# A change to a kernel

A Trainium2 kernel in raw Bass. Each change is traced through the code before it is run; then its result is given, and at the end why.

## The inputs

From the reference program:

~~~python
kernel_name = 'mk_decoder_preln_d2_seqx_r8_41af83'
~~~

The reference program's inputs, by name, type and shape:

~~~text
x: float32 [16, 128, 256]
ctx_2048: float32 [16, 128, 256]
L0_attn_Wq: float32 [256, 256]
L0_attn_Wk: float32 [256, 256]
L0_attn_Wv: float32 [256, 256]
L0_attn_Wo: float32 [256, 256]
L0_xattn_Wq: float32 [256, 256]
L0_xattn_Wk: float32 [256, 256]
L0_xattn_Wv: float32 [256, 256]
L0_ffn_weight: float32 [256, 256]
L1_attn_Wq: float32 [256, 256]
L1_attn_Wk: float32 [256, 256]
L1_attn_Wv: float32 [256, 256]
L1_attn_Wo: float32 [256, 256]
L1_attn_Wg1: float32 [256, 16]
L1_attn_Wg2: float32 [16, 256]
L1_attn_norm_weight: float32 [256]
L1_xattn_ssm_kernel: float32 [16, 256]
L1_xattn_D: float32 [16]
L1_ffn_norm1_w: float32 [256]
L1_ffn_norm2_w: float32 [256]
L1_ffn_wq: float32 [256, 2048]
L1_ffn_wk: float32 [256, 512]
L1_ffn_wv: float32 [256, 512]
L1_ffn_wo: float32 [2048, 256]
L1_ffn_gate_w: float32 [256, 8]
L1_ffn_w1: float32 [8, 256, 512]
L1_ffn_w3: float32 [8, 256, 512]
L1_ffn_w2: float32 [8, 512, 256]
~~~

## The kernel

This version passes the check below. Parts that the changes do not touch are left out, as marked.

~~~python
from contextlib import ExitStack
import numpy as np
import concourse.bass as bass
from concourse import mybir
F32 = mybir.dt.float32
BF16 = mybir.dt.bfloat16
I32 = mybir.dt.int32
ALU = mybir.AluOpType
ACT = mybir.ActivationFunctionType
AX = mybir.AxisListType
P = 128
B = 16
D = 256
C = D // P
# ... lines 15 to 18 left out
        self.par = n % 2
        self.i = n if base is None else base + n
    def back(self, k):
        return At(self.base, self.n - k, self.count)
    def past(self, k):
        return self.base is not None or self.n >= k
# ... lines 25 to 27 left out
def upto(at, back=0, per=1, more=0):
    assert at.base is not None or (at.n + 1 - back) * per + more > 0
    return (at.i + (1 - back)) * per + more
# ... lines 31 to 33 left out
def upto_half(at):
    return 16 * (at.n // 2 + 1) if at.base is None else at.i * 8 + (16 - 8 * at.par)
def steps(eng, emit, lead, lag, count=B, first=None):
    first = first or (lag + 3) // 2 * 2
    last = first + (count - lead - first) // 2 * 2
# ... lines 39 to 45 left out
class Names:
    def __init__(self, nc, ctx, tag):
        self.nc, self.ctx, self.tag, self.sems = nc, ctx, tag, []
    def sb(self, name, shape, dt=F32):
        return self.ctx.enter_context(self.nc.sbuf_tensor(f"{self.tag}.{name}", shape, dt))
    def ps(self, name, shape, dt=F32):
        return self.ctx.enter_context(self.nc.psum_tensor(f"{self.tag}.{name}", shape, dt))
# ... lines 53 to 55 left out
def rsqrt_seed(nc, y, x):
    return nc.vector.tensor_scalar(y.bitcast(I32), x.bitcast(I32), -0.5, float(0x5F3759DF), ALU.mult, ALU.add)
# ... lines 58 to 65 left out
        last = nc.gpsimd.tensor_tensor(y, y, t, ALU.mult)
        pool.drain()
    return last
X_PARTS = (0, 1, 4, 16)
class Global:
    pass
def allocate(nc, ctx, h):
# ... lines 73 to 75 left out
    g.ctxT = m.sb("ctxT", [P, C, B * P])
    g.ident = m.sb("ident", [P, P])
    g.ident_bf = m.sb("ident_bf", [P, P], BF16)
    g.minus_half = m.sb("minus_half", [P, 1])
    early = m.sb("early", [P, 12288])
# ... lines 81 to 83 left out
    at = 0
    g.ca_wqk, at = cut(at, C, 2 * D)
    g.ca_wv, at = cut(at, C, D)
    g.ca_wo, at = cut(at, C, D)
    g.xa_wq, at = cut(at, C, D)
    g.xa_wk, at = cut(at, C, D)
    g.xa_wv, at = cut(at, C, D)
    g.ql_w, at = cut(at, C, D)
    g.la_wqk, at = cut(at, C, 2 * D)
    g.la_wv, at = cut(at, C, D)
    g.la_wo, at = cut(at, C, D)
    g.la_wg1, at = cut(at, C, 16)
    g.la_wg2, at = early[0:16, at:at + D], at + D
    g.la_norm, at = early[:, at:at + C], at + C
    g.la_decay, at = cut(at, 16, P)
    g.la_cos, at = early[:, at:at + 8], at + 8
    g.la_sin, at = cut(at, 2, 8)
    assert at <= 12288
    at = 2048
    g.ga_wq, at = cut(at, C, 2048)
    g.ga_wk, at = cut(at, C, 512)
    g.ga_wv, at = cut(at, C, 512)
    g.ga_wo, at = cut(at, 16, D)
    assert at <= 12288
    g.early, g.late = early, late
    g.hid = g.ctxT[:].rearrange("p c n -> p (c n)").rearrange("p (b d) -> p b d", b=B)
    g.spare = m.sb("spare", [P, 8192])
    g.cv_row = early[0:16, 11904:11904 + 3 * P - 1]
    g.cv_skip = early[0:16, 11903 + 3 * P:11904 + 3 * P]
# ... lines 113 to 121 stand in the diff
    g.ga_norm, g.mo_norm = m.sb("ga_norm", [P, C]), m.sb("mo_norm", [P, C])
    g.ga_cosT, g.ga_sinT = m.sb("ga_cosT", [P, P]), m.sb("ga_sinT", [P, P])
    g.ga_hidden = m.sb("ga_hidden", [P, P])
    g.quad = m.sb("quad", [P, 4])
    g.pair = m.sb("pair", [P, 2])
    g.x_loaded = [m.sem(f"x_loaded{k}") for k in range(len(X_PARTS) - 1)]
    (g.ident_loaded, g.consts_loaded, g.ca_loaded, g.xa_loaded, g.la_loaded, g.ctx_loaded, g.ga_loaded,
     g.mo_loaded, g.fill) = map(m.sem, (
        "ident_loaded", "consts_loaded", "ca_loaded", "xa_loaded", "la_loaded", "ctx_loaded", "ga_loaded",
        "mo_loaded", "fill"))
    g.const_loads, g.ca_loads, g.xa_loads, g.la_loads = 1, 4, 4, 10
    g.ga_loads, g.mo_loads = 9, 3
    g.m = m
    return g
def fill_v(nc, pool, vd):
# ... lines 137 to 142 stand in the diff
        def _(sp):
            for k in range(len(X_PARTS) - 1):
                part = slice(X_PARTS[k], X_PARTS[k + 1])
                sp.dma_start(g.x[:, part, :], h["x"][:, part, :]).then_inc(g.x_loaded[k], 16)
        @block.scalar
        def _(act):
            act.dma_start(g.ident[:], h["ident"]).then_inc(g.ident_loaded, 16)
# ... lines 150 to 154 left out
        def _(pool):
            nc.gpsimd.memset(g.minus_half[:], -0.5).then_inc(g.fill, 1)
            fill_v(nc, pool, g.vd0)
            pool.wait_ge(g.ident_loaded, 16)
            nc.gpsimd.tensor_copy(g.ident_bf[:], g.ident[:]).then_inc(g.fill, 1)
def layer_norm_stats(nc, m, x_b, par, eps_var_ready):
    dve = nc.vector
    nc.vector.bn_stats(m.stats[:, par, :], x_b)
    dve.drain()
    nc.vector.bn_aggr(m.mv[:, par, 0:2], m.stats[:, par, :])
    dve.drain()
    nc.vector.tensor_scalar(m.mv[:, par, 2:3], m.mv[:, par, 1:2], LN_EPS, None, ALU.add).then_inc(eps_var_ready, 1)
def layer_norm_apply(nc, m, out, x_b, par):
    return nc.vector.tensor_scalar(out, x_b, m.mv[:, par, 0:1], m.rstd[:, par, 0:1], ALU.subtract, ALU.mult)
def channel_attention(nc, g):
    with ExitStack() as ctx:
        m = Names(nc, ctx, "ca")
        xn = m.sb("xn", [P, 2, D])
        m.stats, m.mv, m.rstd = m.sb("stats", [P, 2, 6]), m.sb("mv", [P, 2, 3]), m.sb("rstd", [P, 2, 1])
        xnT = m.sb("xnT", [P, 2, C, P])
# ... lines 175 to 180 left out
        turn = m.ps("turn", [P, 512])
        pqk = m.ps("pqk", [P, 2 * D])
        pv = m.ps("pv", [P, 512])
        psc = m.ps("psc", [P, C, D])
        pmix = m.ps("pmix", [P, C, D])
        pout = m.ps("pout", [P, 512])
        (var_ready, rstd_ready, xn_ready, turned, xnT_ready, qk_done, qk_ready, vT_done, vT_ready, scores_done,
         max_ready, w_ready, wo_ready, mix_done, mix_ready, out_done, x_added) = map(m.sem, (
            "var_ready", "rstd_ready", "xn_ready", "turned", "xnT_ready", "qk_done", "qk_ready", "vT_done",
            "vT_ready", "scores_done", "max_ready", "w_ready", "wo_ready", "mix_done", "mix_ready", "out_done",
            "x_added"))
        g.finished = m.sems
        scale = 8 ** -0.5
        block = ctx.enter_context(nc.Block())
        @block.sync
        def _(sp):
            h = g.h
            sp.dma_start(g.quad[:], h["quad"]).then_inc(g.consts_loaded, 16)
            sp.dma_start(g.xa_wq, h["xa_wq"]).then_inc(g.xa_loaded, 16)
            sp.dma_start(g.xa_wk, h["xa_wk"]).then_inc(g.xa_loaded, 16)
            sp.dma_start(g.xa_wv, h["xa_wv"]).then_inc(g.xa_loaded, 16)
            sp.dma_start(g.ql_w, h["ql_w"]).then_inc(g.xa_loaded, 16)
            for name, to in (("la_wqk", g.la_wqk), ("la_wv", g.la_wv), ("la_wo", g.la_wo), ("la_wg1", g.la_wg1),
                             ("la_wg2", g.la_wg2), ("la_norm", g.la_norm), ("la_decay", g.la_decay), ("la_cos", g.la_cos),
                             ("la_sin", g.la_sin), ("pair", g.pair[:])):
                sp.dma_start(to, h[name]).then_inc(g.la_loaded, 16)
            sp.dma_start(g.ctxT[:], h["ctxR"]).then_inc(g.ctx_loaded, 16)
        @block.gpsimd
# ... lines 209 to 216 stand in the diff
                    if b.past(2):
                        pool.wait_ge(xn_ready, upto(b, back=2))
                    nc.gpsimd.tensor_tensor(m.rstd[:, b.par, :], m.mv[:, b.par, 2:3], g.minus_half[:],
                                            ALU.pow).then_inc(rstd_ready, 1)
            steps(pool, step, 2, 2)
        @block.vector
        def _(dve):
            def step(s):
                b = s.back(2)
                if b.on:
                    dve.wait_ge(out_done, upto(b))
                    nc.vector.tensor_tensor(g.x[:, b.i, :], pout[:, 0:D], g.x[:, b.i, :], ALU.add).then_inc(x_added, 1)
                b = s.back(1)
                if b.on:
                    dve.wait_ge(scores_done, upto(b))
                    nc.vector.tensor_reduce(negmax[:, b.par, :], psc[:], AX.X, ALU.max)
                    dve.drain()
                    nc.vector.tensor_scalar(negmax[:, b.par, :], negmax[:, b.par, :], -scale, None,
                                            ALU.mult).then_inc(max_ready, 1)
                b = s.back(-1)
                if b.on:
                    dve.wait_ge(rstd_ready, upto(b))
                    if b.past(2):
                        dve.wait_ge(turned, upto(b, back=2))
                    layer_norm_apply(nc, m, xn[:, b.par, :], g.x[:, b.i, :], b.par).then_inc(xn_ready, 1)
# ... lines 242 to 255 left out
                if b.on:
                    if b.past(2):
                        dve.wait_ge(xn_ready, upto(b, back=2))
                    layer_norm_stats(nc, m, g.x[:, b.i, :], b.par, var_ready)
                if s.on:
# ... lines 261 to 263 left out
                    nc.vector.tensor_copy(vT[:, s.par, :, :], pv[:, 0:D]).then_inc(vT_ready, 1)
            steps(dve, step, 2, 2)
        @block.scalar
        def _(act):
            def step(s):
                if s.on:
                    act.wait_ge(turned, upto(s))
                    if s.past(2):
                        act.wait_ge(vT_done, upto(s, back=2))
                    nc.scalar.activation(xnT[:, s.par, :, :], turn[:, 0:D], ACT.Copy).then_inc(xnT_ready, 1)
                b = s.back(1)
                if b.on:
# ... lines 276 to 278 left out
                    for c in range(C):
                        last = nc.scalar.activation(w[:, b.par, c, :], psc[:, c, :], ACT.Exp, bias=negmax[:, b.par, c:c + 1],
                                                    scale=scale, accum_out=rowsum[:, b.par, c:c + 1])
                    last.then_inc(w_ready, 1)
                if s.on:
                    act.wait_ge(qk_done, upto(s))
                    if s.past(2):
                        act.wait_ge(scores_done, upto(s, back=2))
                    nc.scalar.activation(qk[:, s.par, :], pqk[:], ACT.Copy).then_inc(qk_ready, 1)
                if b.on:
# ... lines 289 to 291 left out
                    nc.scalar.activation(mix[:, b.par, :, :], pmix[:], ACT.Copy).then_inc(mix_ready, 1)
            steps(act, step, 0, 2)
        @block.tensor
        def _(pe):
            pe.wait_ge(g.ident_loaded, 16)
            pe.wait_ge(g.ca_loaded, 16 * g.ca_loads)
            def step(s):
                if s.on:
                    pe.wait_ge(xn_ready, upto(s))
                    if s.past(1):
                        pe.wait_ge(xnT_ready, upto(s, back=1))
                    for c in range(C):
                        last = nc.tensor.transpose(turn[:, c * P:(c + 1) * P], xn[:, s.par, c * P:(c + 1) * P], g.ident[:])
                    last.then_inc(turned, 1)
                b = s.back(1)
                if b.on:
                    pe.wait_ge(qk_ready, upto(b))
# ... lines 309 to 313 left out
                    last.then_inc(scores_done, 1)
                b = s.back(2)
                if b.on:
                    pe.wait_ge(mix_ready, upto(b))
                    pe.wait_ge(vT_ready, upto(b))
                    if b.past(1):
                        pe.wait_ge(x_added, upto(b, back=1))
# ... lines 321 to 324 left out
                if s.on:
                    pe.wait_ge(xnT_ready, upto(s))
                    if s.past(1):
                        pe.wait_ge(qk_ready, upto(s, back=1))
                    for c in range(C):
                        last = nc.tensor.matmul(pqk[:], xnT[:, s.par, c, :], g.ca_wqk[:, c, :], start=(c == 0), stop=(c == C - 1))
                    last.then_inc(qk_done, 1)
# ... lines 332 to 349 left out
def spread(ap, axis, n):
    v = ap.unsqueeze(axis)
    shape = list(v.shape)
    shape[axis] = n
    return v.broadcast_to(shape)
MAGIC = 12582912.0
Q_MAX = 127.0
def cross_attention_and_quantised_linear(nc, g):
    H, HD = 32, 8
    with ExitStack() as ctx:
        m = Names(nc, ctx, "xa")
        xn = m.sb("xn", [P, 2, D])
        m.stats, m.mv, m.rstd = m.sb("stats", [P, 2, 6]), m.sb("mv", [P, 2, 3]), m.sb("rstd", [P, 2, 1])
        xnT = m.sb("xnT", [P, 2, C, P])
        ctxT = m.sb("ctxT", [P, 2, C, P])
        ctx_loaded = [m.sem(f"ctx_loaded{i}") for i in range(2)]
        sq = m.sb("sq", [P, 2 * D])
        msq, norm, work = m.sb("msq", [P, 2 * H]), m.sb("norm", [P, 2, 2 * H]), m.sb("work", [P, 2 * H])
# ... lines 368 to 375 stand in the diff
        o = m.sb("o", [P, 2, D])
        n = Names(nc, ctx, "ql")
        yn = n.sb("xn", [P, D])
        n.stats, n.mv, n.rstd = n.sb("stats", [P, 2, 6]), n.sb("mv", [P, 2, 3]), n.sb("rstd", [P, 2, 1])
        amax, q_scale = n.sb("amax", [P, 2, 1]), n.sb("q_scale", [P, 2, 1])
        deq = n.sb("deq", [P, 2, 1])
        rounded = n.sb("rounded", [P, D])
        xq = n.sb("xq", [P, 2, D], BF16)
        xqT = n.sb("xqT", [P, 2, C, P], BF16)
        wq = n.sb("wq", [P, C, D], BF16)
        w_sum, w_all, w_scale = n.sb("w_sum", [P, 1]), n.sb("w_all", [P, 1]), n.sb("w_scale", [P, 4])
        ones = n.sb("ones", [P, P])
# ... lines 388 to 399 stand in the diff
            "msq_ready", "norm_ready", "qk_ready", "qk_turned", "kT_ready", "qT_ready", "scores_done",
            "exp_done", "pv_done", "oT_ready", "o_turned", "o_ready", "x_added"))
        (q_var_ready, q_rstd_ready, rounded_ready, xq_ready, xq_turned, xqT_ready,
         y_done, y_added, w_sum_ready, wq_ready, filled) = map(n.sem, (
            "var_ready", "rstd_ready", "rounded_ready", "xq_ready", "xq_turned",
            "xqT_ready", "y_done", "y_added", "w_sum_ready", "wq_ready", "filled"))
        block = ctx.enter_context(nc.Block())
        @block.sync
        def _(sp):
            def step(s):
                if s.on:
                    if s.past(2):
                        sp.wait_ge(v_done, upto(s, back=2))
                    sp.dma_start(ctxT[:, s.par, :, :], g.h["ctxT"][:, :, bass.ts(s.i, P)]).then_inc(ctx_loaded[s.par], 16)
            steps(sp, step, 0, 0, first=2)
        @block.gpsimd
        def _(pool):
# ... lines 417 to 421 left out
            def step(s):
                b = s.back(3)
                if b.on:
                    pool.wait_ge(o_ready, upto(b))
                    nc.gpsimd.tensor_tensor(g.x[:, b.i, :], g.x[:, b.i, :], o[:, b.par, :], ALU.add).then_inc(x_added, 1)
# ... lines 427 to 431 left out
                if s.on:
                    pool.wait_ge(msq_ready, upto(s))
                    newton_rsqrt(nc, pool, norm[:, s.par, :], msq[:], work[:], 3).then_inc(norm_ready, 1)
                b = s.back(-2)
                if b.on:
                    pool.wait_ge(var_ready, upto(b))
                    if b.past(2):
                        pool.wait_ge(xn_ready, upto(b, back=2))
                    nc.gpsimd.tensor_tensor(m.rstd[:, b.par, :], m.mv[:, b.par, 2:3], g.minus_half[:],
                                            ALU.pow).then_inc(rstd_ready, 1)
# ... lines 442 to 448 left out
        def _(dve):
            dve.wait_ge(g.consts_loaded, 16 * g.const_loads)
            def quantise_weight():
                dve.wait_ge(g.xa_loaded, 16 * g.xa_loads)
                nc.vector.tensor_reduce(w_sum[:], g.ql_w, AX.XY, ALU.add, apply_absolute_value=True).then_inc(w_sum_ready, 1)
                dve.wait_ge(w_sum_ready, 2)
                nc.vector.tensor_scalar(w_scale[:, 0:1], pc[:, 0:1], 1.0 / (D * D), 1e-6, ALU.mult, ALU.max)
                dve.drain()
                nc.vector.reciprocal(w_scale[:, 1:2], w_scale[:, 0:1])
                dve.drain()
                nc.vector.tensor_scalar(w_tmp, g.ql_w, w_scale[:, 1:2], MAGIC, ALU.mult, ALU.add)
                dve.drain()
                nc.vector.tensor_scalar(w_tmp, w_tmp, MAGIC + 1.0, MAGIC - 1.0, ALU.min, ALU.max)
                dve.drain()
                nc.vector.tensor_scalar(wq[:], w_tmp, -MAGIC, None, ALU.add).then_inc(wq_ready, 1)
                nc.vector.tensor_scalar(w_scale[:, 2:3], w_scale[:, 0:1], 1.0 / Q_MAX, None, ALU.mult)
# ... lines 465 to 503 stand in the diff
                    dve.drain()
                    nc.vector.tensor_reduce(amax[:, c.par, :], yn[:], AX.X, ALU.max, apply_absolute_value=True)
                    dve.drain()
                    nc.vector.tensor_scalar(amax[:, c.par, :], amax[:, c.par, :], 1e-8, None, ALU.max)
                    dve.drain()
                    nc.vector.tensor_scalar(deq[:, c.par, :], amax[:, c.par, :], w_scale[:, 2:3], None, ALU.mult)
                    nc.vector.reciprocal(q_scale[:, c.par, :], amax[:, c.par, :])
# ... lines 511 to 532 stand in the diff
                    if c.past(1):
# ... lines 534 to 539 stand in the diff
                        dve.wait_ge(qk_turned, upto(s, back=2))
                    nc.vector.tensor_tensor(qkn[:, s.par, :].rearrange("p (h d) -> p h d", d=HD),
                                            pqk[:].rearrange("p (h d) -> p h d", d=HD),
                                            spread(norm[:, s.par, :], 2, HD), ALU.mult).then_inc(qk_ready, 1)
            steps(dve, step, 2, 4)
# ... lines 545 to 594 stand in the diff
            pe.wait_ge(g.xa_loaded, 16 * g.xa_loads)
            def sum_weight():
                pe.wait_ge(w_sum_ready, 1)
                pe.wait_ge(filled, 1)
                nc.tensor.matmul(pc[:, 0:1], ones[:], w_sum[:], start=True, stop=True).then_inc(w_sum_ready, 1)
# ... lines 600 to 606 stand in the diff
                        pe.wait_ge(y_added, upto(c, back=1))
# ... lines 608 to 631 stand in the diff
                        pe.wait_ge(wq_ready, 1)
# ... lines 633 to 674 stand in the diff
                        pe.wait_ge(o_ready, upto(a, back=1))
                    for k in range(4):
                        last = nc.tensor.transpose(pot[:, k, :], oT[:, k, :], g.ident[:])
                    last.then_inc(o_turned, 1)
            steps(pe, step, 0, 4)
def linear_attention(nc, g):
    H, HD = 16, 16
    with ExitStack() as ctx:
        m = Names(nc, ctx, "la")
        xn = m.sb("xn", [P, 2, D])
        m.stats, m.mv, m.rstd = m.sb("stats", [P, 2, 6]), m.sb("mv", [P, 2, 3]), m.sb("rstd", [P, 2, 1])
        xnT = m.sb("xnT", [P, 2, C, P])
# ... lines 687 to 690 left out
        kT = m.sb("kT", [P, 2, C, P])
        qT = m.sb("qT", [P, 2, C, 2, P])
        vd = [g.vd0[:, 2 * k:2 * k + 2, :] for k in range(2)]
        g1T = m.sb("g1T", [16, P])
        gate = m.sb("gate", [P, 2, D])
        a_mat = [g.late[:, 4096 + k * 2048:4096 + (k + 1) * 2048].rearrange("p (h t) -> p h t", h=H) for k in range(2)]
        oT = m.sb("oT", [P, C, P])
        u, usq = m.sb("u", [P, D]), m.sb("usq", [P, D])
        msq, norm = m.sb("msq", [P, H]), m.sb("norm", [P, H])
        un, unT = m.sb("un", [P, D]), m.sb("unT", [P, C, P])
        n2 = Names(nc, ctx, "cn")
        n2.stats, n2.mv, n2.rstd = n2.sb("stats", [P, 2, 6]), n2.sb("mv", [P, 2, 3]), n2.sb("rstd", [P, 2, 1])
        xn2 = n2.sb("xn", [P, D])
        (var2_ready, rstd2_ready, xn2_ready, turned2, qT2_ready, zero_ready, taps_loaded, row_ready, row_stored) = map(n2.sem, (
            "var_ready", "rstd_ready", "xn_ready", "turned", "qT_ready", "zero_ready", "taps_loaded", "row_ready", "row_stored"))
        turn, turn2 = m.ps("turn", [P, 512]), m.ps("turn2", [P, 2, C, P])
        pqk, pvx, po, pot = m.ps("pqk", [P, 2 * D]), m.ps("pvx", [P, 512]), m.ps("po", [P, 512]), m.ps("pot", [P, 512])
        pv, pout = pvx[:, 0:D], pvx[:, D:2 * D]
        px2 = pot[:, D:2 * D]
        ps = m.ps("ps", [P, 2, 512])
        pon, pun = pot[:, 0:D], ps[:, 0, 0:D]
        (var_ready, rstd_ready, xn_ready, turned, xnT_ready, qk_done, sigm_ready, silu_ready, v_done, v_ready, g1_done, g1_ready,
         gate_done, gate_ready, rot_ready, qk_ready, qk_turned, kT_ready, qT_ready, scores_done, a_ready, av_done,
         oT_ready, o_turned, u_ready, usq_ready, msq_ready, norm_ready, un_ready, un_turned, unT_ready, out_done,
         x_added, filled) = map(m.sem, (
# ... lines 716 to 729 left out
        def _(pool):
            nc.gpsimd.memset(g.cv_row[:, 0:P - 1], 0.0).then_inc(zero_ready, 1)
            def step(s):
# ... lines 733 to 741 left out
                if a.on:
                    pool.wait_ge(msq_ready, upto(a))
                    nc.gpsimd.tensor_tensor(norm[:], msq[:], g.minus_half[:].broadcast_to([P, H]), ALU.pow).then_inc(norm_ready, 1)
                if s.on:
                    pool.wait_ge(rot_ready, upto(s))
                    if s.past(2):
                        pool.wait_ge(qk_turned, upto(s, back=2))
                    nc.gpsimd.tensor_tensor(qkr[:, s.par, :], by_cos[:], by_sin[:], ALU.add).then_inc(qk_ready, 1)
                b = s.back(-2)
                if b.on:
                    pool.wait_ge(var_ready, upto(b))
                    if b.past(2):
                        pool.wait_ge(xn_ready, upto(b, back=2))
                    nc.gpsimd.tensor_tensor(m.rstd[:, b.par, :], m.mv[:, b.par, 2:3], g.minus_half[:],
                                            ALU.pow).then_inc(rstd_ready, 1)
            steps(pool, step, 2, 3)
        @block.vector
        def _(dve):
# ... lines 760 to 763 left out
            def decay(b, r):
                dve.wait_ge(scores_done, upto(b, back=1, per=4, more=r + 1))
# ... lines 766 to 768 left out
            def step(s):
# ... lines 770 to 773 left out
                if b.on:
                    dve.wait_ge(qk_turned, upto(b))
                    if b.past(2):
                        dve.wait_ge(scores_done, upto(b, back=2, per=4))
                    nc.vector.tensor_tensor(qT[:, b.par, :, :, :], spread(turn2[:, 0, :, :], 2, 2),
                                            spread(spread(g.pair[:], 1, C), 3, P), ALU.mult).then_inc(qT_ready, 1)
                if a.on:
                    dve.wait_ge(o_turned, upto(a))
# ... lines 782 to 787 left out
                if a.on:
# ... lines 789 to 791 left out
                    nc.vector.tensor_scalar(msq[:], msq[:], 1.0 / HD, 1e-6, ALU.mult, ALU.add).then_inc(msq_ready, 1)
                n = s.back(-1)
                if n.on:
                    dve.wait_ge(rstd_ready, upto(n))
                    if n.past(2):
                        dve.wait_ge(turned, upto(n, back=2))
# ... lines 798 to 885 left out
        def _(pe):
            pe.wait_ge(g.la_loaded, 16 * g.la_loads)
            pe.wait_ge(filled, 1)
            def step(s):
# ... lines 890 to 916 left out
                if b.on:
# ... lines 918 to 921 left out
                    for r in range(4):
                        if b.past(1) or r >= 2:
                            pe.wait_ge(a_ready, upto(b, back=1, per=4, more=r - 1))
                        rows = slice(32 * r, 32 * r + 32)
# ... lines 926 to 945 left out
                if b.on:
# ... lines 947 to 950 left out
                    for h in range(H):
                        gr, hh = h // 8, h % 8
# ... lines 953 to 979 left out
def gated_convolution(nc, g):
    H, HD = 16, 8
    HB = B // 2
    ROW = P - 1 + 2 * P
    with ExitStack() as ctx:
        m = Names(nc, ctx, "cv")
        qT = g.cv_qT
        oT = g.late[:, 4096:8192].rearrange("p (c b t) -> p c b t", c=C, b=B)
# ... lines 988 to 991 left out
        kv_ready, y_done, z_ready, o_ready, o_turned, x_added = map(m.sem, (
# ... lines 993 to 1082 left out
E, F = 8, 512
REGION = B * P + P
TILES = 2 * B * P // P + E - 1
SPARE = E - 1
ROW = D + 2
def allocate_moe(nc, g):
    m = g.m
    g.rows = nc.dram_tensor("mo_rows", [E * REGION + SPARE * P, ROW], F32, kind="Internal").ap()
    g.acc = nc.dram_tensor("mo_acc", [B * P + P, D], F32, kind="Internal").ap()
    g.tile_expert, g.tile_row = m.sb("tile_expert", [P, TILES], I32), m.sb("tile_row", [P, TILES], I32)
class Router:
# ... lines 1094 to 1097 left out
        self.before, self.before_bf, self.ones = m.sb("before", [P, P]), m.sb("before_bf", [P, P], BF16), m.sb("ones", [P, P], BF16)
# ... lines 1099 to 1102 left out
        self.xnT = m.sb("hnT", [P, 2, C, P])
# ... lines 1104 to 1107 left out
        self.both = m.sb("both", [P, 2, E], BF16)
        self.earlier = m.sb("earlier", [P, E], BF16)
        self.place, self.at = m.sb("place", [P, E]), m.sb("at", [P, 2, E])
# ... lines 1111 to 1115 left out
        self.past = space[:, 0:TILES * E].rearrange("p (t e) -> p t e", e=E)
        self.expert_f, self.start_f = m.sb("expert_f", [P, TILES]), m.sb("start_f", [P, TILES])
        self.turn, self.plog, self.prank = bank[:, 0:D], bank[:, D:D + E], bank[:, D + E:D + 2 * E]
# ... lines 1119 to 1176 left out
    def rows(self, dve, s):
# ... lines 1178 to 1221 left out
        tiles, past, expert_f, start_f = self.tiles, self.past, self.expert_f, self.start_f
# ... lines 1223 to 1262 left out
    def copy_xnT(self, act, s):
# ... lines 1264 to 1266 left out
        for c in range(C):
            last = self.nc.scalar.activation(self.xnT[:, s.par, c, :], self.turn[:, c * P:(c + 1) * P], ACT.Copy,
                                             scale=self.g.mo_norm[:, c:c + 1])
# ... lines 1270 to 1294 left out
def grouped_attention(nc, g):
    H, KV, HD = 16, 4, 128
    REP = H // KV
    NB = KV + 1
    scale = HD ** -0.5
    with ExitStack() as ctx:
        m = Names(nc, ctx, "ga")
        xn = m.sb("xn", [P, 2, D])
        m.stats, m.mv = m.sb("stats", [P, 2, 6]), m.sb("mv", [P, 2, 3])
        m.rstd, rms, t = m.sb("rstd", [P, 2, 1]), m.sb("rms", [P, 2, 1]), m.sb("t", [P, 1])
        xnT = m.sb("xnT", [P, C, P])
# ... lines 1306 to 1309 left out
        negmax, inv = m.sb("negmax", [P, 2, REP]), m.sb("inv", [P, 2, REP])
# ... lines 1311 to 1315 left out
        turn, pout = turn_out[:, 0:D], turn_out[:, D:2 * D]
# ... lines 1317 to 1320 left out
        pv = ppT
# ... lines 1322 to 1475 left out
        def _(act):
# ... lines 1477 to 1483 left out
            def exps(b, r):
                act.wait_ge(max_ready, upto_part(b, KV, r))
                if b.past(1) or r >= 2:
                    act.wait_ge(p_turned, upto_part(b, KV, r - 2))
                for j in range(REP):
                    last = nc.scalar.activation(e[:, r % 2, j * P:(j + 1) * P], psc[:, r % 2, j * P:(j + 1) * P], ACT.Exp,
                                                bias=negmax[:, r % 2, j:j + 1], scale=scale, accum_out=inv[:, r % 2, j:j + 1])
                last.then_inc(e_ready, 1)
# ... lines 1492 to 1552 left out
        def _(pe):
            pe.wait_ge(g.ga_loaded, 16 * g.ga_loads)
            def kq(s, r):
# ... lines 1556 to 1558 left out
                for j in range(REP):
                    w, at = (g.ga_wk, j) if r == 0 else (g.ga_wq, REP * (r - 1) + j)
# ... lines 1561 to 1564 left out
            def scores(b, r):
                pe.wait_ge(kqT_ready, upto_part(b, NB, r + 1))
                if b.past(1) or r >= 2:
                    pe.wait_ge(e_ready, upto_part(b, KV, r - 2))
                for j in range(REP):
                    last = nc.tensor.matmul(psc[:, r % 2, j * P:(j + 1) * P], kqT[:, b.par, r + 1, j * P:(j + 1) * P],
                                            kqT[:, b.par, 0, r * P:(r + 1) * P], start=True, stop=True)
                last.then_inc(scores_done, 1)
# ... lines 1573 to 1635 left out
def experts(nc, g):
    with ExitStack() as ctx:
# ... lines 1638 to 1641 left out
        xnT = m.sb("xnT", [P, 2, C, P])
# ... lines 1643 to 1645 left out
        turn, p1, p3, phT, py = m.ps("turn", [P, 512]), m.ps("p1", [P, F]), m.ps("p3", [P, F]), m.ps("phT", [P, F]), m.ps("py", [P, 512])
# ... lines 1647 to 1765 left out
def constants():
    f = np.float32
    ident = np.eye(P, dtype=f)
    part = np.arange(P)
    quad = ((part[:, None] % 32) // 8 == np.arange(4)).astype(f)
# ... lines 1771 to 1786 left out
    before = (part[:, None] < part[None, :]).astype(f)
    hidden = np.where(part[None, :] <= part[:, None], 0.0, -3e38).astype(f)
    return dict(ident=ident, quad=quad, pair=pair, la_cos=la_cos, la_sin=la_sin, la_decay=decay,
                ga_cosT=np.concatenate([ga_cos.T, ga_cos.T]), ga_sinT=ga_sin.reshape(P, P).T, before=before, hidden=hidden)
def chunked(w):
    return np.ascontiguousarray(w.reshape(-1, P, w.shape[-1]).transpose(1, 0, 2))
def layouts(i):
# ... lines 1794 to 1797 left out
    h = dict(
# ... lines 1799 to 1801 left out
        xa_wq=chunked(i["L0_xattn_Wq"].T), xa_wk=chunked(kv[0::2].T), xa_wv=chunked(kv[1::2].T),
# ... lines 1803 to 1840 left out
~~~

## The check

Each version is built for the chip and then run in the instruction-level simulator with its race detector on. The run must end, and the outputs must be finite and agree with the reference within bounds. A version can fail by a data race, a semaphore race, a deadlock, NaN or inf, wrong values, a read of memory that it has not written, or a refusal by the build. The simulator fills memory that was never written with NaN and refuses most reads of bytes that still belong to an earlier tile.

## Change 1, to the kernel above

~~~diff
--- before.py
+++ after.py
@@ -113,9 +113,8 @@
     g.cv_rows = nc.dram_tensor("cv_rows", [16, 3 * P - 1], F32, kind="Internal").ap()
     g.cv_qT = late[:, 0:4096].rearrange("p (c b t) -> p c b t", c=C, b=B)
     g.vd0 = g.spare[:, 0:4608].rearrange("p (g c) -> p g c", g=4)
-    g.vd1 = g.spare[:, 4608:8064].rearrange("p (g c) -> p g c", g=3)
-    g.vd1_last = early[:, 10240:11392].rearrange("p (g c) -> p g c", g=1)
     g.ql_tmp = early[:, 11392:11904].rearrange("p (c n) -> p c n", c=C)
+    g.xa_vd = g.spare[:, 4608:6720].rearrange("p (k q y) -> p k q y", k=2, q=2)
     g.mo_w1 = g.spare[:].rearrange("p (e c f) -> p e c f", e=8, c=C)
     g.mo_w2 = late[:, 0:8192].rearrange("p (e f d) -> p e f d", e=8, f=4)
     g.mo_w3 = early[:, 0:8192].rearrange("p (e c f) -> p e c f", e=8, c=C)
@@ -137,6 +136,11 @@
     nc.gpsimd.memset(vd, 0.0)
     pool.drain()
     nc.gpsimd.memset(vd.rearrange("p g (h c) -> p g h c", c=144)[:, :, :, 8:16], 1.0)
+def fill_value_windows(nc, pool, vd):
+    nc.gpsimd.memset(vd, 0.0)
+    pool.drain()
+    for k in range(2):
+        nc.gpsimd.memset(vd[:, k, :, 0:512].rearrange("p q (g z) -> p q g z", z=32)[:, :, :, 8:16], 1.0)
 def load_first(nc, g, h):
     with nc.Block() as block:
         @block.sync
@@ -209,8 +213,7 @@
         def _(pool):
             def step(s):
                 if s.base is None and s.n == 2:
-                    fill_v(nc, pool, g.vd1)
-                    fill_v(nc, pool, g.vd1_last)
+                    fill_value_windows(nc, pool, g.xa_vd)
                 b = s.back(-2)
                 if b.on:
                     pool.wait_ge(var_ready, upto(b))
@@ -368,8 +371,7 @@
         qkn = m.sb("qkn", [P, 2, 2 * D])
         kT = m.sb("kT", [P, 2, C, P])
         qT = m.sb("qT", [P, 2, C, 4, P])
-        vd = [[g.vd0[:, k, :] for k in range(4)], [g.vd1[:, k, :] for k in range(3)] + [g.vd1_last[:, 0, :]]]
-        vd_parts = [((g.vd0, 0, 4),), ((g.vd1, 0, 3), (g.vd1_last, 3, 4))]
+        vd = g.xa_vd
         oT = m.sb("oT", [P, 4, P])
         e = [g.late[:, n * 4096:(n + 1) * 4096].rearrange("p (h n) -> p h n", h=H) for n in range(2)]
         inv = m.sb("inv", [P, 2, H])
@@ -388,12 +390,13 @@
         magic = n.sb("magic", [P, 1])
         w_tmp = g.ql_tmp
         turn, turn2 = m.ps("turn", [P, 512]), m.ps("turn2", [P, 2, C, P])
-        pv = turn[:, D:2 * D]
-        pqk, po, pot = m.ps("pqk", [P, 2 * D]), m.ps("po", [P, 4, P]), m.ps("pot", [P, 4, P])
-        ps = m.ps("ps", [P, 2, 512])
+        pv, po = turn[:, D:2 * D], turn[:].rearrange("p (g n) -> p g n", g=4)
+        pot = turn2[:].rearrange("p t k n -> p (t k) n")
+        pqk = m.ps("pqk", [P, 2 * D])
+        ps = m.ps("ps", [P, 4, 512])
         pc = m.ps("pc", [P, 512])
         pcT = pc[:, 0:P].bitcast(BF16)
-        pov = pot[:].rearrange("p g (h t d) -> p (g h) t d", h=8, t=2)
+        pov = pot.rearrange("p g (h t d) -> p (g h) t d", h=8, t=2)
         (var_ready, rstd_ready, xn_ready, turned, xnT_ready, qk_done, sq_ready, v_done, v_ready, msq_ready, norm_ready,
          qk_ready, qk_turned, kT_ready, qT_ready, scores_done, exp_done, pv_done, oT_ready, o_turned, o_ready, x_added) = map(m.sem, (
             "var_ready", "rstd_ready", "xn_ready", "turned", "xnT_ready", "qk_done", "sq_ready", "v_done", "v_ready",
@@ -465,39 +468,38 @@
             def step(s):
                 if s.base is None and s.n == 2:
                     quantise_weight()
-                b = s.back(1)
+                a, b, c = s.back(2), s.back(1), s.back(3)
                 if b.on:
                     dve.wait_ge(qk_turned, upto(b))
                     if b.past(2):
-                        dve.wait_ge(scores_done, upto(b, back=2, per=8))
-                    for k in range(C):
-                        last = nc.vector.tensor_tensor(qT[:, b.par, k, :, :], spread(turn2[:, 0, k, :], 1, 4),
-                                                       spread(g.quad[:], 2, P), ALU.mult)
-                    last.then_inc(qT_ready, 1)
-                c = s.back(4)
-                if c.on:
-                    dve.wait_ge(y_done, upto(c))
-                    nc.vector.scalar_tensor_tensor(out=g.x[:, c.i, :], in0=pc[:, D:2 * D], scalar=deq[:, c.par, :],
-                                                   in1=g.x[:, c.i, :], op0=ALU.mult, op1=ALU.add).then_inc(y_added, 1)
-                b = s.back(3)
-                if b.on:
-                    dve.wait_ge(o_turned, upto(b))
-                    nc.vector.reciprocal(inv[:, b.par, :], pov[:, :, 1, 0])
-                    dve.drain()
-                    if b.past(2):
-                        dve.wait_ge(x_added, upto(b, back=2))
-                    nc.vector.tensor_tensor(o[:, b.par, :].rearrange("p (h d) -> p h d", h=H), pov[:, :, 0, :],
-                                            spread(inv[:, b.par, :], 2, HD), ALU.mult).then_inc(o_ready, 1)
-                b = s.back(-1)
-                if b.on:
-                    dve.wait_ge(rstd_ready, upto(b))
-                    if b.past(2):
-                        dve.wait_ge(turned, upto(b, back=2))
-                    layer_norm_apply(nc, m, xn[:, b.par, :], g.x[:, b.i, :], b.par).then_inc(xn_ready, 1)
-                c = s.back(3)
+                        dve.wait_ge(scores_done, upto(b, back=2, per=2))
+                    nc.vector.tensor_tensor(qT[:, b.par, :, :, :], spread(turn2[:, 0, :, :], 2, 4),
+                                            spread(spread(g.quad[:], 1, C), 3, P), ALU.mult).then_inc(qT_ready, 1)
+                d = s.back(4)
+                if d.on:
+                    dve.wait_ge(y_done, upto(d))
+                    nc.vector.scalar_tensor_tensor(out=g.x[:, d.i, :], in0=pc[:, D:2 * D], scalar=deq[:, d.par, :],
+                                                   in1=g.x[:, d.i, :], op0=ALU.mult, op1=ALU.add).then_inc(y_added, 1)
+                n1 = s.back(-1)
+                if n1.on:
+                    dve.wait_ge(rstd_ready, upto(n1))
+                    if n1.past(2):
+                        dve.wait_ge(turned, upto(n1, back=2))
+                    layer_norm_apply(nc, m, xn[:, n1.par, :], g.x[:, n1.i, :], n1.par).then_inc(xn_ready, 1)
                 if c.on:
                     dve.wait_ge(x_added, upto(c))
                     layer_norm_stats(nc, n, g.x[:, c.i, :], c.par, q_var_ready)
+                if s.on:
+                    dve.wait_ge(sq_ready, upto(s))
+                    if s.past(1):
+                        dve.wait_ge(norm_ready, upto(s, back=1))
+                    nc.vector.tensor_reduce(msq[:], sq[:].rearrange("p (h d) -> p h d", d=HD), AX.X, ALU.add)
+                    dve.drain()
+                    nc.vector.tensor_scalar(msq[:], msq[:], 1.0 / HD, 1e-6, ALU.mult, ALU.add)
+                    dve.drain()
+                    if s.past(2):
+                        dve.wait_ge(qk_ready, upto(s, back=2))
+                    rsqrt_seed(nc, norm[:, s.par, :], msq[:]).then_inc(msq_ready, 1)
                 if c.on:
                     dve.wait_ge(q_rstd_ready, upto(c))
                     layer_norm_apply(nc, n, yn[:], g.x[:, c.i, :], c.par)
@@ -511,22 +513,11 @@
                     dve.drain()
                     nc.vector.tensor_scalar(q_scale[:, c.par, :], q_scale[:, c.par, :], Q_MAX, None, ALU.mult)
                     dve.drain()
-                if s.on:
-                    dve.wait_ge(sq_ready, upto(s))
-                    if s.past(1):
-                        dve.wait_ge(norm_ready, upto(s, back=1))
-                    nc.vector.tensor_reduce(msq[:], sq[:].rearrange("p (h d) -> p h d", d=HD), AX.X, ALU.add)
-                    dve.drain()
-                    nc.vector.tensor_scalar(msq[:], msq[:], 1.0 / HD, 1e-6, ALU.mult, ALU.add)
-                    dve.drain()
-                    if s.past(2):
-                        dve.wait_ge(qk_ready, upto(s, back=2))
-                    rsqrt_seed(nc, norm[:, s.par, :], msq[:]).then_inc(msq_ready, 1)
-                b = s.back(-2)
-                if b.on:
-                    if b.past(2):
-                        dve.wait_ge(xn_ready, upto(b, back=2))
-                    layer_norm_stats(nc, m, g.x[:, b.i, :], b.par, var_ready)
+                n2 = s.back(-2)
+                if n2.on:
+                    if n2.past(2):
+                        dve.wait_ge(xn_ready, upto(n2, back=2))
+                    layer_norm_stats(nc, m, g.x[:, n2.i, :], n2.par, var_ready)
                 if c.on:
                     nc.vector.tensor_scalar(yn[:], yn[:], q_scale[:, c.par, :], MAGIC, ALU.mult, ALU.add)
                     dve.drain()
@@ -534,6 +525,14 @@
                         dve.wait_ge(xq_ready, upto(c, back=1))
                     nc.vector.tensor_scalar(rounded[:], yn[:], MAGIC + Q_MAX, MAGIC - Q_MAX, ALU.min,
                                             ALU.max).then_inc(rounded_ready, 1)
+                if a.on:
+                    dve.wait_ge(o_turned, upto(a))
+                    nc.vector.reciprocal(inv[:, a.par, :], pov[:, :, 1, 0])
+                    dve.drain()
+                    if a.past(2):
+                        dve.wait_ge(x_added, upto(a, back=2))
+                    nc.vector.tensor_tensor(o[:, a.par, :].rearrange("p (h d) -> p h d", h=H), pov[:, :, 0, :],
+                                            spread(inv[:, a.par, :], 2, HD), ALU.mult).then_inc(o_ready, 1)
                 if s.on:
                     dve.wait_ge(norm_ready, upto(s))
                     if s.past(2):
@@ -545,50 +544,49 @@
         @block.scalar
         def _(act):
             def step(s):
-                c = s.back(4)
+                a, b, c = s.back(2), s.back(1), s.back(4)
+                if s.on:
+                    act.wait_ge(turned, upto(s))
+                    if s.past(2):
+                        act.wait_ge(qk_done, upto(s, back=2))
+                    nc.scalar.activation(xnT[:, s.par, :, :], turn[:, 0:D], ACT.Copy).then_inc(xnT_ready, 1)
+                if b.on:
+                    act.wait_ge(qk_turned, upto(b))
+                    act.wait_ge(qT_ready, upto(b))
+                    if b.past(2):
+                        act.wait_ge(scores_done, upto(b, back=2, per=2))
+                    nc.scalar.activation(kT[:, b.par, :, :], turn2[:, 1, :, :], ACT.Copy).then_inc(kT_ready, 1)
                 if c.on:
                     act.wait_ge(xq_turned, upto(c))
                     if c.past(2):
                         act.wait_ge(y_done, upto(c, back=2))
                     nc.scalar.activation(xqT[:, c.par, :, :], pcT, ACT.Copy).then_inc(xqT_ready, 1)
                 if s.on:
-                    act.wait_ge(turned, upto(s))
-                    if s.past(2):
-                        act.wait_ge(qk_done, upto(s, back=2))
-                    nc.scalar.activation(xnT[:, s.par, :, :], turn[:, 0:D], ACT.Copy).then_inc(xnT_ready, 1)
-                b = s.back(1)
-                if b.on:
-                    act.wait_ge(qk_turned, upto(b))
-                    act.wait_ge(qT_ready, upto(b))
-                    if b.past(2):
-                        act.wait_ge(scores_done, upto(b, back=2, per=8))
-                    nc.scalar.activation(kT[:, b.par, :, :], turn2[:, 1, :, :], ACT.Copy).then_inc(kT_ready, 1)
-                if s.on:
                     act.wait_ge(qk_done, upto(s))
                     if s.past(1):
                         act.wait_ge(msq_ready, upto(s, back=1))
                     nc.scalar.activation(sq[:], pqk[:], ACT.Square).then_inc(sq_ready, 1)
                 if b.on:
+                    act.wait_ge(v_done, upto(b))
                     if b.past(2):
                         act.wait_ge(pv_done, upto(b, back=2))
-                    for r in range(8):
-                        act.wait_ge(scores_done, upto(b, back=1, per=8, more=r + 1))
-                        nc.scalar.activation(e[b.par][:, 4 * r:4 * r + 4, :], ps[:, r % 2, :], ACT.Exp,
-                                             scale=HD ** -0.5).then_inc(exp_done, 1)
-                a = s.back(2)
+                    nc.scalar.activation(vd[:, b.par, :, 0:512].rearrange("p q (g z) -> p q g z", z=32)[:, :, :, 0:HD],
+                                         pv.rearrange("p (g q d) -> p q g d", q=2, d=HD), ACT.Copy).then_inc(v_ready, 1)
+                def exps(k):
+                    act.wait_ge(scores_done, upto(b, back=1, per=2, more=k + 1))
+                    nc.scalar.activation(e[b.par][:, 16 * k:16 * k + 16, :].rearrange("p h n -> p (h n)"),
+                                         ps[:].rearrange("p j n -> p (j n)"), ACT.Exp, scale=HD ** -0.5).then_inc(exp_done, 1)
+                if b.on:
+                    if b.past(2):
+                        act.wait_ge(pv_done, upto(b, back=2))
+                    exps(0)
                 if a.on:
                     act.wait_ge(pv_done, upto(a))
                     if a.past(1):
                         act.wait_ge(o_turned, upto(a, back=1))
-                    nc.scalar.activation(oT[:], po[:], ACT.Copy).then_inc(oT_ready, 1)
-                if s.on:
-                    act.wait_ge(v_done, upto(s))
-                    if s.past(2):
-                        act.wait_ge(pv_done, upto(s, back=2))
-                    for part, lo, hi in vd_parts[s.par]:
-                        last = nc.scalar.activation(part.rearrange("p g (h c) -> p g h c", c=144)[:, :, :, 0:HD],
-                                                    pv.rearrange("p (g h d) -> p g h d", g=4, h=8)[:, lo:hi], ACT.Copy)
-                    last.then_inc(v_ready, 1)
+                    nc.scalar.activation(oT[:], po, ACT.Copy).then_inc(oT_ready, 1)
+                if b.on:
+                    exps(1)
             steps(act, step, 0, 4)
         @block.tensor
         def _(pe):
@@ -600,7 +598,7 @@
             def step(s):
                 if s.base is None and s.n == 2:
                     sum_weight()
-                c = s.back(4)
+                a, b, c = s.back(2), s.back(1), s.back(4)
                 if c.on:
                     pe.wait_ge(xq_ready, upto(c))
                     if c.past(1):
@@ -608,24 +606,31 @@
                     for k in range(C):
                         last = nc.tensor.transpose(pcT[:, k * P:(k + 1) * P], xq[:, c.par, k * P:(k + 1) * P], g.ident_bf[:])
                     last.then_inc(xq_turned, 1)
-                b = s.back(1)
+                if s.on:
+                    pe.wait_ge(xn_ready, upto(s))
+                    for k in range(C):
+                        last = nc.tensor.transpose(turn[:, k * P:(k + 1) * P], xn[:, s.par, k * P:(k + 1) * P], g.ident[:])
+                    last.then_inc(turned, 1)
                 if b.on:
                     pe.wait_ge(qk_ready, upto(b))
-                    if b.past(1):
-                        pe.wait_ge(kT_ready, upto(b, back=1))
-                    if b.past(1):
-                        pe.wait_ge(qT_ready, upto(b, back=1))
+                    if b.past(2):
+                        pe.wait_ge(o_ready, upto(b, back=2))
                     for t in range(2):
                         for k in range(C):
                             last = nc.tensor.transpose(turn2[:, t, k, :], qkn[:, b.par, t * D + k * P:t * D + (k + 1) * P], g.ident[:])
                     last.then_inc(qk_turned, 1)
                 if s.on:
-                    pe.wait_ge(xn_ready, upto(s))
-                    if s.past(1):
-                        pe.wait_ge(v_ready, upto(s, back=1))
+                    pe.wait_ge(ctx_loaded[s.par], upto_half(s))
                     for k in range(C):
-                        last = nc.tensor.transpose(turn[:, k * P:(k + 1) * P], xn[:, s.par, k * P:(k + 1) * P], g.ident[:])
-                    last.then_inc(turned, 1)
+                        nc.tensor.matmul(pqk[:, D:2 * D], ctxT[:, s.par, k, :], g.xa_wk[:, k, :], start=(k == 0), stop=(k == C - 1))
+                    pe.wait_ge(xnT_ready, upto(s))
+                    for k in range(C):
+                        last = nc.tensor.matmul(pqk[:, 0:D], xnT[:, s.par, k, :], g.xa_wq[:, k, :], start=(k == 0), stop=(k == C - 1))
+                    last.then_inc(qk_done, 1)
+                if b.on:
+                    for k in range(C):
+                        last = nc.tensor.matmul(pv, ctxT[:, b.par, k, :], g.xa_wv[:, k, :], start=(k == 0), stop=(k == C - 1))
+                    last.then_inc(v_done, 1)
                 if c.on:
                     pe.wait_ge(xqT_ready, upto(c))
                     if c.base is None and c.n == 0:
@@ -633,42 +638,32 @@
                     for k in range(C):
                         last = nc.tensor.matmul(pc[:, D:2 * D], xqT[:, c.par, k, :], wq[:, k, :], start=(k == 0), stop=(k == C - 1))
                     last.then_inc(y_done, 1)
-                if s.on:
-                    pe.wait_ge(ctx_loaded[s.par], upto_half(s))
-                    if s.past(1):
-                        pe.wait_ge(qk_ready, upto(s, back=1))
-                    for k in range(C):
-                        nc.tensor.matmul(pqk[:, D:2 * D], ctxT[:, s.par, k, :], g.xa_wk[:, k, :], start=(k == 0), stop=(k == C - 1))
-                    pe.wait_ge(xnT_ready, upto(s))
-                    for k in range(C):
-                        last = nc.tensor.matmul(pqk[:, 0:D], xnT[:, s.par, k, :], g.xa_wq[:, k, :], start=(k == 0), stop=(k == C - 1))
-                    last.then_inc(qk_done, 1)
-                a = s.back(2)
+                def scores(k):
+                    for j in range(4):
+                        rows = slice(32 * j, 32 * j + 32)
+                        last = nc.tensor.matmul(ps[:, j, :], kT[rows, b.par, k, :], qT[rows, b.par, k, :, :], start=True, stop=True)
+                    last.then_inc(scores_done, 1)
                 if b.on:
                     pe.wait_ge(kT_ready, upto(b))
                     pe.wait_ge(qT_ready, upto(b))
+                    if b.past(1):
+                        pe.wait_ge(exp_done, upto(b, back=1, per=2))
+                    scores(0)
+                    pe.wait_ge(v_ready, upto(b))
                 if a.on:
-                    pe.wait_ge(exp_done, upto(a, per=8))
-                    if a.past(1):
-                        pe.wait_ge(oT_ready, upto(a, back=1))
-                for r in range(8):
-                    if b.on:
-                        k, rows = r // 4, slice(32 * (r % 4), 32 * (r % 4) + 32)
-                        if b.past(1) or r >= 2:
-                            pe.wait_ge(exp_done, upto(b, back=1, per=8, more=r - 1))
-                        nc.tensor.matmul(ps[:, r % 2, :], kT[rows, b.par, k, :], qT[rows, b.par, k, :, :],
-                                         start=True, stop=True).then_inc(scores_done, 1)
-                    if a.on:
-                        for t in range(4 * r, 4 * r + 4):
-                            gr, hh = t // 8, t % 8
-                            last = nc.tensor.matmul(po[:, gr, :], vd[a.par][gr][:, hh * P:(hh + 1) * P], e[a.par][:, t, :],
-                                                    start=(hh == 0), stop=(hh == 7))
-                if a.on:
+                    pe.wait_ge(v_ready, upto(a))
+                    pe.wait_ge(exp_done, upto(a, per=2))
+                    for gr in range(4):
+                        for q in range(2):
+                            for j in range(4):
+                                at = q * 512 + (gr * 4 + j) * 32
+                                last = nc.tensor.matmul(po[32 * j:32 * j + 32, gr, :],
+                                                        vd[:, a.par, :, :].rearrange("p q y -> p (q y)")[:, at:at + 32],
+                                                        e[a.par][:, gr * 8 + 2 * j + q, :], start=(q == 0), stop=(q == 1))
                     last.then_inc(pv_done, 1)
-                if s.on:
-                    for k in range(C):
-                        last = nc.tensor.matmul(pv, ctxT[:, s.par, k, :], g.xa_wv[:, k, :], start=(k == 0), stop=(k == C - 1))
-                    last.then_inc(v_done, 1)
+                if b.on:
+                    pe.wait_ge(exp_done, upto(b, back=1, per=2, more=1))
+                    scores(1)
                 if a.on:
                     pe.wait_ge(oT_ready, upto(a))
                     if a.past(1):
~~~

### Trace

1. Hunks, in order.
- `allocate`: `vd1` and `vd1_last` go. `xa_vd` is spare columns 4608:6720, shaped [P,2,2,528].
- New `fill_value_windows`; the channel-attention pool step calls it at n == 2.
- Cross attention: `vd = g.xa_vd`. `po` covers all of `turn` and `pot` all of `turn2`. `ps` has 4 banks.
- - Vector step: reordered, one qT op, `o` moved to item a = s-2 near the end.
- Scalar step: v copy moves to b = s-1; two 2048-wide exps.
- Tensor step: pv for b, scores as two batches of four row tiles, PV as 32-column tiles. Several waits go.

2. PSUM space: turn 1, turn2 1, pqk 1, ps 4, pc 1 make 8 banks of 2 KiB, exactly the 8 that exist. Spare: 6720 is below the old end 8064.

3. Do the writer and the reader of `xa_vd` use the same layout? Rows q are 528 wide, yet the read offset is `q * 512 + (gr * 4 + j) * 32`. The writer puts v at q*528 + 32g + 0..7, with ones at +8..15. For q=0 the window holds v at 0..7, ones at 8..15, zeros at 16..31. For q=1 the window starts 16 before the row's group g, so v falls at 16..23 and ones at 24..31. Positions 0..15 are zeros of group g-1; for g=0 they are columns 512..527 of row 0, zeroed by `memset(vd, 0.0)`. The last read ends at column 1024 of 1056. The mismatch is a deliberate shift of 16.

4. Head order. `pv.rearrange("p (g q d) -> p q g d")` gives head 2g+q; with g = 4gr+j that is 8gr+2j+q, the index in `e[a.par][:, gr * 8 + 2 * j + q, :]`. Output partition is 32j+16q, equal to 16·(2j+q). After the transpose, `pov` reads (h t d) with h = 2j+q, values at t=0 and sums at t=1. Scores bank j in batch k holds heads 16k+4j+0..3, and `exps(k)` writes 16k:16k+16 in the same order.

5. Accumulation flags in `po`. Order is gr, q, j: four starts at q=0 in quadrants 0 to 3, then four adds. Does a start at j=1 erase j=0's bits? The Trainium skill's PSUM page gives the zero region as bank × written quadrants, so quadrant 0 keeps its bits. The next gr starts after both q of the former gr, whose data remains. All 128 partitions and 4 column blocks get written before oT reads them. Column tiles may share a bank with disjoint partitions. The four score row tiles go to four different banks, as that page demands.

6. Operand forms. qT output, turn2 spread and quad spread are all [P,2,4,128], the same rank as linear attention's pair product. The v copy is [P,2,16,8] on both sides. The exp reads 2048 contiguous fp32 over four banks, below ScalarE's 4K PSUM limit; the advanced-details page allows multi-bank reads. Stationary [128,32] and moving [128,128] give 32 partitions starting at 32j.

7. Bank `turn`, now shared by transposes, pv and po. At tensor step s the transpose no longer waits for v_ready(s-1). Could older data still be in use? Step s-1 passed `wait_ge(v_ready, upto(b))` for s-2, xnT_ready(s-1), and at its end oT_ready(s-3). All former readers are finished. pv(s-1) comes after xnT_ready(s), so ACT is not reading the left half. po(s-2) comes after v_ready(s-1). The dropped oT_ready(a-1) wait was met by the previous step's tail. At s=16 and 17, where s or b is off, the same earlier waits cover it: po(15) follows step 16's v_ready(15).

8. Bank `turn2`, now also `pot`. Transposes for b=s-1 overwrite pot(s-3). The line `pe.wait_ge(o_ready, upto(b, back=2))` asks for s-2 increments, i.e. items 0..s-3. At s=3 it asks 1, and pot(0) was written in step 2; at s=2 no pot exists. Conversely pot(s-2) overwrites qk(s-1), whose readers are kT and qT; both are waited before scores(0). ACT reads turn2 only after qT_ready, so it does not collide with DVE. Covered.

9. Bank `pqk`: the old qk_ready(s-1) wait before the k matmul vanished, but the b section just above waits `qk_ready, upto(b)`, the same count. sq(s-1) precedes it through sq_ready and DVE.

10. Bank group `ps`. scores(0) of b waits exp_done 2b; scores(1) waits 2b+1. For b=0 these are no wait and 1; for b=7, 14 and 15. exps(0) waits scores_done 2b+1, exps(1) 2b+2. kT and qT reuse waits 2(b-1), both batches of b-2.

11. SBUF slots. vd[b.par] and e[b.par] wait pv_done(b-2). ctxT[b.par] is now read a step later, but SP still waits v_done(s-2) before reloading that parity. Its arrival was waited in step s-1. o[a.par] waits x_added(a-2); oT waits o_turned(a-1).

12. Deadlock at a middle trip s=8.
- PE: xn_ready(8) is from DVE step 7; qk_ready(7) and o_ready(5) are also from DVE step 7.
- DVE step 7 waits o_turned(5), the end of PE step 7, which needs no later DVE result than qT_ready(6), first in DVE step 7.
- ACT: xnT(8), kT(7), xqT(4), sq(8), v(7), exps(0), oT(6), exps(1). PE supplies turned, qk_turned, qk_done, v_done, y_done, scores(0), pv(6), scores(1). ACT's v(7) lets PE pass v_ready, and its exps(0) lets scores(1) pass.
- DVE y_done(4) needs xqT(4), after qT_ready(7), which DVE has already issued.
- DVE x_added(5) needs o_ready(5), from step 7. msq_ready(8) comes before the wait for norm_ready(8). No cycle appears.

13. First trips: s=0 gives DVE and ACT only layer-norm and projection work. At s=1, b=0 runs v, scores and exps. At s=2 DVE's quantise waits w_sum_ready 2; PE reaches `sum_weight()` after step 1, which needs only DVE step 1's qT. Last: s=17 runs a=15, and the s-3, s-4 items drain afterwards. The pool's c lines are left out; its printed waits fit.

14. Moved DVE code: the msq block now precedes the q_rstd wait, touching sq, msq and norm only. yn is untouched between its scaling and rounding. The drain between `reciprocal(inv)` and its use remains.

15. Fill. Pool zeroes, drains, then sets ones in columns 8..15 on the same partitions, in the earlier block, at the place where vd1 was filled. vd0 is still filled in `load_first` for linear attention, whose v copy is left out.

16. No fault was found. The riskiest access is po over the whole `turn` bank beside ACT's read of pv; `pe.wait_ge(v_ready, upto(b))` closes it. The forecast is a pass, with some doubt for unseen pool lines and quadrant-wise flag handling.

Verdict before the run: it passes the check (chance of passing: 86 in 100).

### Result

The version passed the check. It also gave the right result on a Trainium2 chip.

## Why change 1 passed

A near version failed with a data race:

~~~text
PsumBankConflict: PSUM bank conflict (core 0): PE WRITE(xa.turn2) and the earlier DVE READ(xa.turn2) both use PSUM bank 1, partitions 0-31, and nothing orders them: the earlier instruction is DVE instruction #524 and engine PE is only synchronized with DVE instructions through #522.
Prior Instruction I-1638 : DVE TensorTensor wait:S[xa.x_added]>=13 out=[dt.float32@xa.o_set:[[512, 128], [1, 256]]] in=[dt.float32@xa.turn2_set:[[512, 128], [16, 32], [1, 8]], dt.float32@xa.inv_set:[[64, 128], [1, 32], [0, 8]]] op=AluOpType.mult  update:S[xa.o_ready]++1
[cut]
~~~

From that version to this one:

~~~diff
--- before.py
+++ after.py
@@ -667,4 +667,6 @@
                 if a.on:
                     pe.wait_ge(oT_ready, upto(a))
+                    if a.past(1):
+                        pe.wait_ge(o_ready, upto(a, back=1))
                     for k in range(4):
                         last = nc.tensor.transpose(pot[:, k, :], oT[:, k, :], g.ident[:])
~~~

`pot` now lies on `turn2`, so bank 1 holds the q/k transposes and the output transposes in turn. In steps where b is on and past 2, `pe.wait_ge(o_ready, upto(b, back=2))` makes PE wait for s-2 increments before it overwrites `pot`. That is the same count as the tail wait `pe.wait_ge(o_ready, upto(a, back=1))`, so there the tail wait is redundant.

The drain differs. At s=17, b would be item 16 and is off, while a=15 is on. Its `pot` transposes overwrite item 14, which DVE reads in step 16. `oT_ready` for item 15 does not order that read: ACT's copy into `oT` waits only for `pv_done` and `o_turned`. The tail wait asks for 15 increments, hence item 14's.

The near version lacks exactly this wait. Its message names a PE write and an earlier DVE read of `xa.turn2`, whose `xa.x_added>=13` matches `upto(a, back=2)` at a=14, so the write is item 15's transposes. The rule that an unordered PE write and DVE read on one bank and quadrant conflict comes from the message. The PSUM page says the same of the chip.

The wait also stands in the earlier kernel; there it guarded `pot` as its own tensor. The near version on a chip: not run.

The trace in hindsight. Step 8 reached the right bank but left its deciding case out. Its "Covered." rests on `pe.wait_ge(o_ready, upto(b, back=2))` and on the kT and qT waits. At s=17 b is off, so none of these run; the reader to order is item 14's `o`, and only the tail `o_ready` wait, quoted nowhere in the trace, orders it. Step 13 reached s=17 without asking this. Step 13's "needs only DVE step 1's qT" is also false: PE step 1 waits too for `qk_ready` of item 0 and `xn_ready` of item 1, both issued in DVE step 0, so no cycle follows. The layout and flag reasoning of steps 3 to 5 agrees with the pass and the chip result. The pool lines for c in step 13 and linear attention's v copy in step 15 are left out, as the trace itself says, so neither can be checked here; the fill of `vd0` and its use in linear attention are printed.

To carry over. When a change puts two pipelined PSUM tiles on one bank, check the drain steps separately: a wait under the newer item's condition no longer runs there, and the older item's write needs its own wait for the bank's last reader unless another wait that still runs, or an earlier one, already covers that reader.
